# Edge types for the early value groups fetched in one block into reused weight storage, with the low halves of the layer-0 table moved to GpSimd and the setup steps re-spaced

A Trainium2 kernel in raw Bass, reviewed for correctness before it was run.

## The reference

~~~python
import numpy as np
import jax
import jax.numpy as jnp
def _softmax(x, axis=-1):
    return jax.nn.softmax(x, axis=axis)
def _gelu(x):
    return jax.nn.gelu(x, approximate=True)
def _silu(x):
    return jax.nn.silu(x)
def _sigmoid(x):
    return jax.nn.sigmoid(x)
def _layernorm(x, axis=-1, eps=1e-05):
    m = jnp.mean(x, axis=axis, keepdims=True)
    v = jnp.var(x, axis=axis, keepdims=True)
    return (x - m) / jnp.sqrt(v + eps)
def _scatter_add(tgt, idx, src, axis=0):
    return tgt.at[idx].add(src)
def _segment_sum(src, seg, n):
    return jax.ops.segment_sum(src, seg, n)
kernel_name = 'mk_gnn_preln_d2_gnn_r8_6b447d'
def setup_inputs(seed: int=0):
    np.random.seed(seed)
    _w = jnp.asarray
    def _rec_inputs():
        import jax
        import jax.numpy as jnp
        _gk = jax.random.key(seed)
        x = -6.415e-05 + 1 * jax.random.normal(jax.random.fold_in(_gk, 1), (1250, 512), jnp.float32)
        src = jax.random.randint(jax.random.fold_in(_gk, 2), (40000,), 0, 1250, jnp.int32)
        dst = jnp.minimum((1250 * jax.random.uniform(jax.random.fold_in(_gk, 3), (40000,)) ** 2.0).astype(jnp.int32), 9999)
        _o = jnp.argsort(dst, stable=True)
        src = src[_o]
        dst = dst[_o]
        edge_type_32 = jax.random.randint(jax.random.fold_in(_gk, 13), (40000,), 0, 32, jnp.int32)
        edge_weight1 = jax.random.uniform(jax.random.fold_in(_gk, 14), (40000, 1), jnp.float32, 0.0, 0.999996)
        return (x, src, dst, edge_type_32, edge_weight1)
    x, src, dst, edge_type_32, edge_weight1 = _rec_inputs()
    def _L0_gnn_setup():
        import jax, jax.numpy as jnp
        import numpy as np
        N_NODES = 2500
        N_EDGES = 40000
        IN_FEAT = 512
        OUT_FEAT = 512
        NUM_RELS = 32
        NUM_BASES = 8
        key = jax.random.key(seed)
        ks = jax.random.split(key, 8)
        x = jax.random.normal(ks[0], (N_NODES, IN_FEAT), dtype=jnp.float32)
        bases = jax.random.normal(ks[1], (NUM_BASES, IN_FEAT, OUT_FEAT), dtype=jnp.float32) * (1.0 / np.sqrt(IN_FEAT))
        w_comp = jax.random.normal(ks[2], (NUM_RELS, NUM_BASES), dtype=jnp.float32) * (1.0 / np.sqrt(NUM_BASES))
        h_bias = jnp.zeros((OUT_FEAT,), dtype=jnp.float32)
        norm = jax.random.uniform(ks[3], (N_EDGES, 1), dtype=jnp.float32)
        src = jax.random.randint(ks[4], (N_EDGES,), 0, N_NODES, dtype=jnp.int32)
        dst = jax.random.randint(ks[5], (N_EDGES,), 0, N_NODES, dtype=jnp.int32)
        etype = jnp.sort(jax.random.randint(ks[6], (N_EDGES,), 0, NUM_RELS, dtype=jnp.int32))
        return {'x': x, 'bases': bases, 'w_comp': w_comp, 'h_bias': h_bias, 'norm': norm, 'src': src, 'dst': dst, 'etype': etype}
    _L0_gnn_all = _L0_gnn_setup()
    _L0_gnn_in = {k: v for k, v in _L0_gnn_all.items() if k in ('bases', 'w_comp', 'h_bias')}
    del _L0_gnn_all
    def _L1_gnn_setup():
        import jax, jax.numpy as jnp
        import numpy as np
        N_NODES = 6250
        N_EDGES = 50000
        IN_DIM = 512
        OUT_DIM = 512
        key = jax.random.key(seed)
        k1, k2, k3, k4 = jax.random.split(key, 4)
        x = jax.random.normal(k1, (N_NODES, IN_DIM), dtype=jnp.float32)
        edge_index = jax.random.randint(k2, (2, N_EDGES), 0, N_NODES, dtype=jnp.int64)
        W = jax.random.normal(k3, (OUT_DIM, IN_DIM), dtype=jnp.float32) / np.sqrt(IN_DIM)
        b = jax.random.normal(k4, (OUT_DIM,), dtype=jnp.float32) * 0.01
        return {'x': x, 'edge_index': edge_index, 'W': W, 'b': b}
    _L1_gnn_all = _L1_gnn_setup()
    _L1_gnn_in = {k: v for k, v in _L1_gnn_all.items() if k in ('W', 'b')}
    del _L1_gnn_all
    return {'x': x, 'src': src, 'dst': dst, 'edge_type_32': edge_type_32, 'edge_weight1': edge_weight1, 'L0_gnn_bases': _L0_gnn_in['bases'], 'L0_gnn_w_comp': _L0_gnn_in['w_comp'], 'L0_gnn_h_bias': _L0_gnn_in['h_bias'], 'L1_gnn_W': _L1_gnn_in['W'], 'L1_gnn_b': _L1_gnn_in['b']}
def reference(x, src, dst, edge_type_32, edge_weight1, L0_gnn_bases, L0_gnn_w_comp, L0_gnn_h_bias, L1_gnn_W, L1_gnn_b):
    import jax
    import jax.numpy as jnp
    def _L0_gnn_ref(x, bases, w_comp, h_bias, norm, src, dst, etype):
        import jax, jax.numpy as jnp
        import numpy as np
        N_NODES = 2500
        N_EDGES = 40000
        IN_FEAT = 512
        OUT_FEAT = 512
        NUM_RELS = 32
        NUM_BASES = 8
        n_nodes = x.shape[0]
        weight = jnp.einsum('rb,bio->rio', w_comp, bases)
        h_rel = jnp.einsum('ni,rio->rno', x, weight)
        msg = h_rel[etype, src] * norm
        out = jax.ops.segment_sum(msg, dst, num_segments=n_nodes)
        out = out + h_bias
        return out
    def _L1_gnn_ref(x, edge_index, W, b):
        import jax, jax.numpy as jnp
        import numpy as np
        N_NODES = 6250
        N_EDGES = 50000
        IN_DIM = 512
        OUT_DIM = 512
        n = x.shape[0]
        loops = jnp.arange(n, dtype=edge_index.dtype)
        row = jnp.concatenate([edge_index[0], loops])
        col = jnp.concatenate([edge_index[1], loops])
        deg = jax.ops.segment_sum(jnp.ones(row.shape[0], dtype=x.dtype), row, num_segments=n)
        dis = jax.lax.rsqrt(deg)
        norm = dis[row] * dis[col]
        h = x @ W.T + b
        out = jax.ops.segment_sum(norm[:, None] * h[row], col, num_segments=n)
        return jax.nn.relu(out)
    edge_index = jnp.stack([src, dst])
    h = jnp.maximum(_layernorm(x, axis=-1), 0.0)
    x = x + _L0_gnn_ref(h, L0_gnn_bases, L0_gnn_w_comp, L0_gnn_h_bias, edge_weight1, src, dst, edge_type_32)
    h = jnp.maximum(_layernorm(x, axis=-1), 0.0)
    x = x + _L1_gnn_ref(h, edge_index, L1_gnn_W, L1_gnn_b)
    return x
_drawn_inputs = setup_inputs
def setup_inputs(seed=0):
    import zlib
    import numpy as np
    out = dict(_drawn_inputs(seed))
    spreads = {'L0_gnn_h_bias': (0.0, 0.269)}
    factors = {'L1_gnn_b': 8.0}
    for name, (base, spread) in spreads.items():
        noise = np.random.default_rng([zlib.crc32(name.encode()), seed]).standard_normal(out[name].shape)
        drawn = base * np.exp(spread * noise) if base else spread * noise
        out[name] = jnp.asarray(drawn.astype(out[name].dtype))
    for name, factor in factors.items():
        out[name] = (out[name] * factor).astype(out[name].dtype)
    return out
~~~

## The kernel before

This version passed the check below.

Parts that the change does not touch are left out, as marked.

~~~python
import concourse.bass as bass
from concourse import mybir
from contextlib import ExitStack
import math
def gnn_kernel(nc, x, src, dst, etype, ew, bases, w_comp, h_bias, W1, b1, out):
    f32, bf16, f16 = mybir.dt.float32, mybir.dt.bfloat16, mybir.dt.float16
    i32, u32, u16 = mybir.dt.int32, mybir.dt.uint32, mybir.dt.uint16
    ALU = mybir.AluOpType
    ACT = mybir.ActivationFunctionType
    AX = mybir.AxisListType
    P = 128
    N, D = x.shape
    E = src.shape[0]
    R, NB = w_comp.shape
    FT = D // P
    NT = -(-N // P)
    XROWS = [min(P, N - P * i) for i in range(NT)]
    EP, EC = 125, E // 125
    assert EP * EC == E
    ECUT = [(0, 112), (112, EP)]
    PAD_DST = float(1 << 20)
    EPS = 1e-5
    HUP = 2.0 ** 11
    ZDOWN = 2.0 ** -27
    FAC = 4096.0
    TN = 64
    HA = NT // 2
    NTI = 2 * NT
    PORDER = [5, 4, 6, 9, 3, 7, 2, 8, 1, 0]
    PAIR = [(2 * p, NTI - 1 - 2 * p) for p in range(NT)]
    PAIR_OF = [t // 2 if t % 2 == 0 else (NTI - 1 - t) // 2 for t in range(NTI)]
    TORDER = [t for p in PORDER for t in sorted(PAIR[p])]
    TROWS = [min(TN, N - TN * t) for t in range(NTI)]
    ROWS = [TN + TROWS[b] for a, b in PAIR]
    assert all(TROWS[a] == TN for a, b in PAIR)
    COL = [0] * NT
    for n, i in enumerate(sorted(range(NT), key=lambda i: -ROWS[i])):
# ... lines 38 to 45 left out
    SLOTS = [-(-int(E * share(i) + 2.0 * math.sqrt(E * share(i) * (1 - share(i)))) // P) for i in TORDER]
    WIN = [min(TN, 3 + math.ceil(1.2 * P * 2 * math.sqrt(N * min(TN * (i + 1), N)) / E)) for i in TORDER]
    S0 = [sum(SLOTS[:r]) for r in range(NTI)]
    SL = sum(SLOTS)
    LAST = [S0[r] + SLOTS[r] - 1 for r in range(NTI)]
    TILE_AT = [r for r in range(NTI) for _ in range(SLOTS[r])]
    C0 = -(-SL // P)
    SLP = C0 * P
    REP = 14
    WMAX = max(WIN)
    UN = 8
    ROW = 2 * D + P
    BQ = 4
    BATCHES = [(s, min(BQ, S0[r] + SLOTS[r] - s), r) for r in range(NTI) for s in range(S0[r], S0[r] + SLOTS[r], BQ)]
    BATCH_AT = [n for n, (s, k, r) in enumerate(BATCHES) for _ in range(k)]
    SRING = 3
    WPACK, WBITS, WLOAD = 4, 6, 6
    assert TN <= 1 << WBITS
    VB = 8
    VN = SLP // VB
    NVAL = -(-SL // VB)
    VEARLY = 3
    FOUR = P // R
    SPG = VB // FOUR
    TRING = 3
    SLV = NVAL * VB
    rec_d = nc.dram_tensor("edge_records", [E + P, 4], f32, kind="Internal").ap()
    tab0_d = nc.dram_tensor("rows_layer0", [N, ROW], f16, kind="Internal").ap()
    xbase_d = nc.dram_tensor("x_base", [N, D], f32, kind="Internal").ap()
    x1_d = nc.dram_tensor("x_layer1", [N, D], f32, kind="Internal").ap()
    types_d = nc.dram_tensor("types_by_slot", [SLP, P], bf16, kind="Internal").ap()
    cext_d = nc.dram_tensor("counts_any_order", [2, P, NT * N], f16, kind="Internal").ap()
    ctx = ExitStack()
    with ctx:
        def sb(name, shape, dt):
            return ctx.enter_context(nc.sbuf_tensor(name, shape, dt))
        def sem(name):
            return ctx.enter_context(nc.semaphore(name))
        room_b = sb("room_b", [P, (NB + 2) * FT * D], f32)
        base_in = room_b[:, :].rearrange("p (n f o) -> p n f o", f=FT, o=D)
        base_hl = room_b[:, 0:NB * FT * D].bitcast(f16).rearrange("p (n s f o) -> p n s f o", s=2, f=FT, o=D)
# ... lines 87 to 93 left out
        C = room_c[:, :].bitcast(f16).rearrange("p (a d) -> p a d", a=NT)
        u_t = sb("u_t", [P, NT, D], f32)
        w1t = sb("w1t", [P, 2, FT, D], f16)
        b1_t = sb("b1_t", [P, D], f32)
        hb_t = sb("hb_t", [P, D], f32)
# ... lines 99 to 106 left out
        wtT = sb("wtT", [P, SLV], f32)
        types = sb("types", [P, TRING, SPG * P], bf16)
        slots = sb("slots", [1, SLP // WPACK], i32)
        sel = sb("sel", [P, SRING, BQ, NB * WMAX], f32)
        sel_parts = sel[:, :, :, :].rearrange("p r k c -> p (r k c)").bitcast(f16).rearrange(
            "p (r k c n) -> p r k c n", r=SRING, k=BQ, n=2)
        oh_ad = sb("oh_ad", [P, SRING, BQ, HA * WMAX], bf16)
        oh_t = sb("oh_t", [P, 2, VB // 4, P], bf16)
        val_f = sb("val_f", [P, 2, VB, NB], f32)
        c_i = sb("c_i", [P, 2, HA * TN], i32)
        wparts = sb("wparts", [P, 3, 4 * NB], bf16)
        rel = sb("rel", [P, 1], f32)
        ident = sb("ident", [P, P], f32)
        ident_b = ident[:, :].bitcast(bf16).rearrange("p (c k) -> p c k", k=2)[:, :, 1]
        ones = sb("ones", [P, P], f32)
        ones_b = ones[:, :].bitcast(bf16).rearrange("p (c k) -> p c k", k=2)[:, :, 1]
        iota_n = sb("iota_n", [P, HA * WMAX + 1], f32)[:, :]
        assert HA * WMAX >= TN
        masks = sb("masks", [P, 2, BQ, WMAX], bf16)
        column = sb("column", [P, 4], f32)
# ... lines 127 to 135 left out
        SQ_EW, SQ_WC, SQ_W, SQ_B, SQ_BASE, NSQ = 0, 1, 2, 3, 4, 4 + NB
# ... lines 137 to 140 left out
        SC_V, SC_W, SC_U, SC_BASE, NSC = range(5)
# ... lines 142 to 147 left out
        def carve(words, at=0):
            state = [at]
            def take(dt, n):
                a = state[0]
                state[0] += n if dt in (f32, i32, u32) else -(-n // 2)
                assert state[0] <= words.shape[1], (state[0], words.shape)
                return words[:, a:state[0]].bitcast(dt)
            return take
# ... lines 156 to 158 left out
        TZ = 5
        table_z = take_z(f16, TZ * 2 * D).rearrange("p (t s d) -> p t s d", s=2, d=D)
        table_c = take_c(f16, (NT - TZ) * 2 * D).rearrange("p (t s d) -> p t s d", s=2, d=D)
        oh_lt = take_c(bf16, NTI * EC)[0:EP, :].rearrange("p (r c) -> p r c", c=EC)
        past = take_c(f32, 4)
        t_i = take_z(i32, EC)[0:EP, :]
        ga = take_z(bf16, EC)[0:EP, :]
        iota_i = take_z(i32, P)
        part_i = take_z(i32, 1)
        blk_i = take_z(i32, 1)
        ident_fac = take_z(bf16, 2 * P).rearrange("p (s c) -> p s c", s=2)
        blk, wc, wbm = take_z(f32, 1), take_z(f32, NB), take_z(f32, 4)
        wblk = take_z(f32, 4 * NB).rearrange("p (t b) -> p t b", b=NB)
        take_w = carve(w1t[:, :, :, :].rearrange("p s f o -> p (s f o)").bitcast(f32))
        padr = take_w(f32, C0 * P * 4).rearrange("p (c e k) -> p c e k", c=C0, k=4)
        start_v, base_v, win_v, d_base, d_win, a_v, d_v, cnt_v = (take_w(f32, NTI) for _ in range(8))
        steps = take_w(f32, C0 * NTI).rearrange("p (c r) -> p c r", c=C0)
        prod = take_w(f32, C0 * NTI).rearrange("p (c r) -> p c r", c=C0)
        v3, base_p, win_p, off_f, w_f, bw_f, low_f = (take_w(f32, C0) for _ in range(7))
        offs = take_w(u32, C0)
        iota_f = take_w(f32, P)
        take_h = carve(x1_t[:, :, :].rearrange("p k d -> p (k d)"))
        e_src, e_dst, e_typ = (take_h(i32, EC)[0:EP, :] for _ in range(3))
        take_h2 = carve(h_t[:, :])
        e_wt = take_h2(f32, EC)[0:EP, :]
        typ16 = take_h2(bf16, C0 * P).rearrange("p (c e) -> p c e", c=C0)
        take_h3 = carve(hT_t[:, :, :, :].rearrange("p s f n -> p (s f n)").bitcast(f32))
        e_nxt = take_h3(i32, EC)[0:EP, :]
        viol_s = take_h3(f32, 1)[0:EP, :]
        b_row = sel[:, :, :, :].rearrange("p r k c -> p (r k c)")[0:1, 0:D]
        squares = val[:, :, :].rearrange("p t b -> p (t b)")
        junk = squares[:, SLV * NB - FT * D // 2:].bitcast(bf16)
        take_v = carve(squares[:, 0:SLV * NB - FT * D // 2], VEARLY * VB * NB)
        side_f, tile_f = take_v(f32, SLV), take_v(f32, SLV)
        tile_s = take_v(u32, SLV)
# ... lines 194 to 196 left out
        gap_max = take_g(f32, SL)[0:1, :]
        assert all(TROWS[i] == TN for i in TORDER[:-1])
        rec = rec_w[0:EP, :].rearrange("p (c k) -> p c k", k=4)
        NSAME = SL - REP
        row_f, same, pack_f = rec_w[0:1, 0:SLP], rec_w[0:1, SLP:3 * SLP], rec_w[0:1, 3 * SLP:3 * SLP + SLP // WPACK]
        hops = same[:, NSAME:NSAME + SL + 1]
        bad = same[:, 2 * SLP - 1:]
        assert NSAME + SL + 1 < 2 * SLP
        take_g = carve(gath_flat.bitcast(f32), 5 * ROW // 2)
        win_c, valid, dloc_f, code_f = (take_g(f32, SLV) for _ in range(4))
        have, ok3 = take_g(f32, 1), take_g(f32, 3)
        ok = take_g(f32, 1)
        PS = ctx.enter_context(nc.psum_tensor("PS", [P, 8, D], f32))
        CB, PB, MB, PB2 = 4, 5, 6, 7
        PBANK = [(PB, PB2)[q % 2] for q in range(NT)]
        def table_of(i):
            return table_z[0:XROWS[i], i, :, :] if i < TZ else table_c[0:XROWS[i], i - TZ, :, :]
        def zbank(f):
            return PS[:, f, :].rearrange("p (b n) -> p b n", n=TN)
        NV = 20
        LOWS, BEARLY = 7, 5
        STEPS = [[] for _ in range(SL + NV)]
        PROD = [[] for _ in range(SL + NV)]
        NM = 3 * NB * FT
        SQ_SETUP, SC_AT, BS_AT, WT_AT = BEARLY, 7, 10, 38
        for r in range(NTI):
            STEPS[LAST[r]].append(("flush", r))
            STEPS[LAST[r] + (3 if r + 1 < NTI else 1)].append(("own", r))
        for n in range(NB):
            STEPS[BS_AT + 3 * n].append(("bsplit", n))
        for n in range(SQ_SETUP, NB):
            STEPS[n - SQ_SETUP].append(("sqb", n))
        STEPS[NB - SQ_SETUP].append(("sqw", 0))
        STEPS[SC_AT].append(("largest", 0))
        STEPS[SC_AT + 1].append(("scale", 0))
        for f in range(FT):
            STEPS[WT_AT + f].append(("wt", f))
        for v in range(VEARLY, NVAL):
            STEPS[VB * v - 23].append(("types", v))
            STEPS[VB * v - 18].append(("look", v))
        STEPS[SL + 1].append(("deg", 0))
        def place_products():
            GATHER, LAND, FREE, READY, RESERVE, FIRST = 5.8, 12.0, 14.0, 15.0, 14, 26
            def edge_units(s):
                return 12 * (NB * WIN[TILE_AT[s]] / D + 0.02) + 0.4
            t_pe = t_g = 0.0
            t_done, t_free, t_ready, t_last = [], 0.0, {}, 0.0
            extra = [0.0] * (SL + NV)
            q = m = 0
            ends = {}
            for s in range(SL):
                r = TILE_AT[s]
                t_g = max(t_g, t_done[s - UN] + 2.0 if s >= UN else 0.0) + GATHER
                t_pe = max(t_pe, t_g + LAND, t_free if s == S0[r] else 0.0) + edge_units(s)
                t_done.append(t_pe)
                if s == LAST[r]:
                    t_free = t_pe + FREE
                    if r % 2:
                        t_ready[r // 2] = t_pe + READY
                t_pe += extra[s]
                if s + 1 == SL:
                    break
                until = max(t_g, t_done[s + 1 - UN] + 2.0 if s + 1 >= UN else 0.0) + GATHER + LAND
                if s == LAST[r]:
                    until = max(until, t_free)
                while q < NT - 1 and q in t_ready and (q or s >= FIRST):
                    due = LAST[2 * q + 4] - 3 if q + 2 < NT else SL
                    stops = sum(s < x < due for x in LAST)
                    left = NM - m - (RESERVE if q == NT - 2 else 0)
                    have = left + NM * sum(k in t_ready for k in range(q + 1, NT - 1))
                    must = 0 if s == LAST[r] else max(0, -(-(left - RESERVE * stops) // max(1, due - s - stops)))
                    if due - s <= 1:
                        must = left
                    begin = t_pe
                    if m == 0:
                        begin = max(begin, t_ready[q])
                        if begin > t_pe + 1.0 and must == 0 and s != LAST[r]:
                            break
                    n = min(left, max(0, int(until - begin + 0.5)))
                    if s != LAST[r]:
                        n = min(n, max(0, have - RESERVE), 6 if q < NT - 2 else -(-left // (due - s)))
                    n = min(left, max(n, must))
                    if n <= 0:
                        break
                    PROD[s].append((q, m, m + n))
                    t_pe = begin + n
                    m += n
# ... lines 284 to 293 left out
            while q < NT:
                n = min(24, NM - m)
                PROD[at].append((q, m, m + n))
                m += n
                if m == NM:
# ... lines 299 to 303 left out
        for q in range(NT):
            at = ends[q] + (0 if any(p == q + 1 for p, _, _ in PROD[ends[q]]) else 1)
            gap = 7 if at < SL - 14 else 1
            STEPS[at].append(("x1", q))
            if q + 1 < NT:
                STEPS[min(at + gap, SL + NV - 3)].append(("turn", q))
                STEPS[min(at + 2 * gap, SL + NV - 2)].append(("proj", q))
        for q in range(NT - 1):
            done = [s for s, ss in enumerate(STEPS) if ("proj", q) in ss][0]
            STEPS[max(SL + 2 + q // 3, done)].append(("usplit", q))
        VEND = max(s for s, ss in enumerate(STEPS) if ss or PROD[s]) + 1
        SHARED = []
        for v in range(VEARLY):
            SHARED += [("look", v)]
        for ss in STEPS:
            SHARED += [k for k in ss if k[0] in ("look", "turn", "proj", "wt", "largest", "scale")]
        SHARED += [("turn", NT - 1), ("proj", NT - 1)]
# ... lines 321 to 342 left out
        s_slotmm = sem("s_slotmm")
        s_tr = sem("s_tr")
        s_have = sem("s_have")
        s_gap = sem("s_gap")
# ... lines 347 to 353 left out
        s_sqd = [sem("s_sqd0"), sem("s_sqd1")]
        s_sqall = [sem("s_sqall0"), sem("s_sqall1")]
        s_sqread = sem("s_sqread")
        s_scaled = sem("s_scaled")
        s_wparts = sem("s_wparts")
        s_stat0 = sem("s_stat0")
        s_sd0 = sem("s_sd0")
        s_nmr0 = sem("s_nmr0")
        s_h0 = sem("s_h0")
        s_h0hi = sem("s_h0hi")
        s_h0lo = sem("s_h0lo")
        s_h0lo_pool = sem("s_h0lo_pool")
        s_tab0 = sem("s_tab0")
        s_typd = sem("s_typd")
        s_types = [sem(f"s_types{k}") for k in range(TRING)]
        s_oht = sem("s_oht")
        s_look = sem("s_look")
        s_vsum = sem("s_vsum")
        s_valf = sem("s_valf")
        s_valhi = sem("s_valhi")
        s_val = sem("s_val")
        s_gathered = [sem(f"s_gathered{k}") for k in range(UN)]
        s_used = sem("s_used")
        s_mask = sem("s_mask")
        s_sel = sem("s_sel")
        s_hi = sem("s_hi")
        s_lo = sem("s_lo")
        s_ci = sem("s_ci")
        s_cand = sem("s_cand")
        s_cst = sem("s_cst")
        s_own = sem("s_own")
# ... lines 385 to 437 left out
        def shared_free(eng, use):
            n = SHARED.index(use)
            kind, k = SHARED[n - 1] if n else ("first", 0)
            if kind == "look":
                eng.wait_ge(s_vsum, k + 1)
            elif kind == "turn":
                eng.wait_ge(s_hlo, k + 1)
            elif kind == "proj":
                eng.wait_ge(s_ub, k + 1)
            elif kind == "wt":
                eng.wait_ge(s_wlo, k + 1)
            elif kind == "largest":
                eng.wait_ge(s_sqd[1], 1)
            else:
                eng.wait_ge(s_sqread, 1 if kind == "first" else 2)
        UHOME = {PORDER[q]: (zt_words[0][:, D * q:D * (q + 1)] if q < 8 else
# ... lines 454 to 481 left out
        FBANK = [(0, 1, 2, 3, 4, 5, 6, 7)[j % 8] for j in range(NT)]
        BEGUN = 5
        @block.sync
        def _(sp):
# ... lines 486 to 491 left out
            def load_base(n):
                sp.dma_start(base_in[:, n + 2, :, :], bases[n, :, :].rearrange("(f p) o -> p f o", p=P)).then_inc(s_bin[n], 16)
            sp.wait_ge(s_ident_fac, 4)
            for lo, hi, side in ((0, HA, 0), (HA, NT - 1, 1)):
                sp.dma_start(tab0_d[P * lo:P * hi, 2 * D:ROW].rearrange("(t p) c -> p t c", p=P).bitcast(bf16),
                             ident_fac[:, side, :].unsqueeze(1).to_broadcast([P, hi - lo, P])).then_inc(s_tab0, 16)
            sp.dma_start(tab0_d[P * (NT - 1):N, 2 * D:ROW].bitcast(bf16), ident_fac[0:XROWS[NT - 1], 1, :]).then_inc(s_tab0, 16)
            for i in range(NT):
                sp.wait_ge(s_xin[i], 16)
                sp.dma_start(xbase_d[P * i:P * i + XROWS[i], :], x_in[0:XROWS[i], i, :]).then_inc(s_xbase, 16)
            load_base(0)
            sp.wait_ge(s_padr, 16 * C0)
            for n in range(1, BEARLY):
                load_base(n)
            def load_types(v):
                if v >= TRING:
                    sp.wait_ge(s_oht, v - TRING + 1)
                for t in range(FOUR):
                    s = VB * v + SPG * t
                    sp.dma_start(types[R * t:R * (t + 1), v % TRING, :],
                                 types_d[s:s + SPG, :].rearrange("(p j) e -> p (j e)", p=1).to_broadcast([R, SPG * P])).then_inc(
                                     s_types[v % TRING], 16)
            sp.wait_ge(s_loc, 2 * C0)
            for c in range(C0):
                sp.dma_start(types_d[P * c:P * (c + 1), :], typ16[:, c, :]).then_inc(s_typd, 16)
            for i in range(NT):
                if i == 4:
                    sp.wait_ge(s_typd, 16 * C0)
                    load_types(0)
                if i < LOWS:
                    sp.wait_ge(s_h0lo_pool, i + 1)
                else:
                    sp.wait_ge(s_h0lo, i - LOWS + 1)
                sp.dma_start(tab0_d[P * i:P * i + XROWS[i], 0:2 * D],
                             table_of(i).rearrange("p s d -> p (s d)")).then_inc(s_tab0, 16)
            for v in range(1, TRING):
                load_types(v)
            for n in range(BEARLY, NB):
                load_base(n)
            sp.dma_start(hb_t[:, :], h_bias.rearrange("(p d) -> p d", p=1).to_broadcast([P, D])).then_inc(s_bias, 16)
            sp.dma_start(b1_t[:, :], b1.rearrange("(p d) -> p d", p=1).to_broadcast([P, D])).then_inc(s_bias, 16)
            sp.wait_ge(s_flag, 1)
            any_order = sp.value_load(flag[0:1, 0:1], min_val=0, max_val=1)
            with sp.If(any_order > 0):
                sp.wait_ge(s_xbase, 16 * NT)
                sp.wait_ge(s_any_xi, 1)
                for i in range(NT):
                    for d, n, p in halves(i):
                        sp.dma_start(x_row[p:p + n, :], x[d:d + n, :]).then_inc(s_any_out, 16)
                    sp.wait_ge(s_any_out, 32 * (2 * i + 1))
                    sp.wait_ge(s_any_fin, i + 1)
                    for d, n, p in halves(i):
                        sp.dma_start(xbase_d[d:d + n, :], any_x[p:p + n, i, :]).then_inc(s_any_out, 16)
                    sp.wait_ge(s_any_out, 32 * (2 * i + 2))
                for k in range(2 * NT):
                    sp.wait_ge(s_any_fin, NT + k + 1)
                    sp.dma_start(cext_d[k % 2, :, N * (k // 2):N * (k // 2 + 1)], any_stage).then_inc(s_any_out, 16)
                    sp.wait_ge(s_any_out, 64 * NT + 16 * (k + 1))
            def load_x(q):
                for d, n, p in halves(PORDER[q]):
                    sp.dma_start(x1_t[p:p + n, q % 2, :], xbase_d[d:d + n, :]).then_inc(s_xb[q % 2], 16)
            sp.wait_ge(s_tab0, 16 * (NT + 3))
            sp.dma_start(w_in, W1.rearrange("(c p) i -> p c i", p=P)).then_inc(s_win, 16)
            sp.wait_ge(s_xbase, 16 * NT)
            for v in range(TRING, TRING + VEARLY):
                load_types(v)
            load_x(0)
            load_x(1)
            def keep_x1(q):
                sp.wait_ge(s_x1, q + 1)
                for d, n, p in halves(PORDER[q]):
                    sp.dma_start(x1_d[d:d + n, :], x1_t[p:p + n, q % 2, :]).then_inc(s_x1_out[q % 2], 16)
                if q + 2 < NT:
                    sp.wait_ge(s_x1_out[q % 2], 32 * (q // 2 + 1))
                    sp.wait_ge(s_stat1, q + 1)
                    sp.wait_ge(s_h1, q + 1)
                    load_x(q + 2)
            for s in range(VEND):
                for kind, k in STEPS[s]:
                    if kind == "types" and TRING + VEARLY <= k + TRING < NVAL:
                        load_types(k + TRING)
                    elif kind == "x1" and k < NT - 1:
                        keep_x1(k)
            for k in range(2):
                sp.wait_ge(s_x1_out[k], 32 * len(range(k, NT - 1, 2)))
            for q in range(NT - 1):
                i = PORDER[q]
                sp.wait_ge(s_uev, q + 1)
                for d, n, p in halves(i):
                    sp.dma_start(u_t[p:p + n, i, :], x1_d[d:d + n, :]).then_inc(s_back[i], 16)
            sp.wait_ge(s_prod, NT)
            with sp.If(any_order > 0):
                for k in range(2):
                    sp.dma_start(cext[:, k, :, :].rearrange("p a d -> p (a d)"), cext_d[k, :, :]).then_inc(s_cext, 16)
            for i in range(NT):
# ... lines 587 to 591 left out
        def _(pool):
# ... lines 593 to 613 left out
            pool.wait_ge(s_offs, 1)
            for c in range(C0):
                pool.indirect_dma_start(
                    out=padr[:, c, :, :].rearrange("p e k -> p (e k)"), out_offset=None, in_=rec_d[:, :],
                    in_offset=bass.IndirectOffsetOnAxis(ap=offs[:, c:c + 1], axis=0)).then_inc(s_padr, 16)
            for i in range(LOWS):
                pool.wait_ge(s_h0hi, i + 1)
                t = table_of(i)
# ... lines 622 to 649 left out
        def _(act):
# ... lines 651 to 689 left out
            def val_hi(v):
                act.wait_ge(s_valf, v + 1)
                a.copy(val_parts[:, VB * v:VB * (v + 1), :, 1].rearrange("p (t j) b -> p j t b", j=SPG),
                       val_f[:, v % 2, :, :].rearrange("p (j t) b -> p j t b", j=SPG)).then_inc(s_valhi, 1)
            def clear(bank, done):
                a.copy(PS[:, bank, :], zeros[:, 0:1].to_broadcast([P, D])).then_inc(done, 1)
            def squares_of(n):
                if n < NB:
# ... lines 698 to 747 left out
            def split_w(f):
                act.wait_ge(s_wtr, f + 1)
                a.activation(w1t[:, 0, f, :], PS[:, MB, :], ACT.Copy, scale=scale[:, SC_W:SC_W + 1]).then_inc(s_whi, 1)
            def normalise(q):
                r = ROWS[PORDER[q]]
# ... lines 753 to 803 left out
        def _(dve):
# ... lines 805 to 822 left out
            for s in range(2):
                for h in range(2):
                    there = slice(TN * h, TN * (h + 1))
                    v.tensor_scalar(ident_fac[there, s, :], iota_f[there, :], part_f[there, :], 1.0 if s == h else FAC,
                                    ALU.is_equal, ALU.mult).then_inc(s_ident_fac, 1)
            v.tensor_scalar(iota_n, iota_f[:, 0:HA * WMAX + 1], 1.0, None, ALU.add)
# ... lines 829 to 833 left out
            dve.wait_ge(s_iota, 4)
            for c in range(C0):
                last = v.tensor_scalar(v3[:, c:c + 1], part_f[:, :], float(P * c), None, ALU.add)
            link(last)
            link(v.tensor_tensor(steps, v3.unsqueeze(2).to_broadcast([P, C0, NTI]),
                                 start_v.unsqueeze(1).to_broadcast([P, C0, NTI]), ALU.is_ge))
            link(v.tensor_tensor(prod, steps, d_base.unsqueeze(1).to_broadcast([P, C0, NTI]), ALU.mult))
            link(v.reduce_sum(base_p, prod, AX.X))
            link(v.tensor_tensor(prod, steps, d_win.unsqueeze(1).to_broadcast([P, C0, NTI]), ALU.mult))
            link(v.reduce_sum(win_p, prod, AX.X))
            def moments0(i):
# ... lines 845 to 854 left out
            link(v.tensor_tensor(d_v[:, 1:NTI], a_v[:, 1:NTI], a_v[:, 0:NTI - 1], ALU.subtract))
            link(v.tensor_tensor(prod, steps, d_v.unsqueeze(1).to_broadcast([P, C0, NTI]), ALU.mult))
            link(v.reduce_sum(off_f, prod, AX.X))
            link(v.scalar_tensor_tensor(off_f, v3, float(P), off_f, ALU.mult, ALU.add))
# ... lines 859 to 871 left out
            link(v.tensor_copy(blk, blk_i))
            dve.wait_ge(s_padr, 16 * C0)
            v.tensor_copy(low_f, padr[:, :, 0, 1])
            link(v.tensor_tensor(w_f, padr[:, :, 0, 1], base_p, ALU.subtract))
# ... lines 876 to 878 left out
            link(v.tensor_tensor(bw_f, base_p, w_f, ALU.add))
            for c in range(C0):
                v.tensor_scalar(padr[:, c, :, 1], padr[:, c, :, 1], bw_f[:, c:c + 1], None, ALU.subtract).then_inc(s_loc, 1)
            for c in range(C0):
                v.tensor_copy(typ16[:, c, :], padr[:, c, :, 2]).then_inc(s_loc, 1)
            def low(i):
# ... lines 885 to 898 left out
            v.reduce_sum(viol_s, viol, AX.X)
            link(v.scalar_tensor_tensor(rel[:, :], blk, -float(R), part_f[:, :], ALU.mult, ALU.add))
            link(v.tensor_scalar(wbm, iota_f[:, 0:4], blk, None, ALU.is_equal))
            link(v.tensor_tensor(wblk, wc.unsqueeze(1).to_broadcast([P, 4, NB]),
                                 wbm.unsqueeze(2).to_broadcast([P, 4, NB]), ALU.mult))
            for s in range(3):
                part = wparts[:, s, :].rearrange("p (t b) -> p t b", b=NB)
# ... lines 906 to 913 left out
            for k in reversed(range(WPACK - 1)):
                there = pack_f if k else slots[0:1, :]
                link(v.scalar_tensor_tensor(there, pack_f, float(1 << WBITS), begins[:, :, k], ALU.mult, ALU.add))
            link(v.tensor_copy(row_f, PS[0:1, PB, 0:SLP]))
            v.tensor_tensor(same[:, 0:NSAME], row_f[:, REP:SL], row_f[:, 0:NSAME], ALU.is_equal)
            dve.wait_ge(s_tr, 1)
            link(v.tensor_copy(dloc_f, PS[:, 1, 0:SLV]))
            link(v.tensor_tensor(valid, dloc_f, win_c, ALU.is_lt))
            link(v.reduce_sum(have, valid[:, 0:SL], AX.X))
            v.tensor_scalar(have, have, -float(E) / P, None, ALU.add).then_inc(s_have, 1)
            dve.wait_ge(s_tr, 2)
            v.tensor_copy(srcs[:, :], PS[:, 2, 0:SLV]).then_inc(s_srcs, 1)
            begin = PS[0:1, CB, 0:SL + 1]
# ... lines 927 to 941 left out
            HH = 1.001 * D
            columns_read(0)
            link(v.tensor_scalar(sq_max[:, :], sq_all[:, SQ_EW:SQ_EW + 1], sq_all[:, SQ_WC:SQ_WC + 1], None, ALU.mult))
            dve.wait_ge(s_tr, 3)
            v.tensor_copy(wtT[:, :], PS[:, 3, 0:SLV])
            link(v.tensor_tensor(bound[:, SC_V:SC_V + 1], sq_max[:, :], sq_max[:, :], ALU.mult))
            dve.wait_ge(s_okmm, 1)
            link(v.tensor_scalar(ok3, PS[:, 0, 0:3], 0.0, None, ALU.is_equal))
            link(v.tensor_reduce(ok, ok3, AX.X, ALU.min))
            v.tensor_scalar(flag[0:1, :], ok[0:1, :], -1.0, 1.0, ALU.mult, ALU.add).then_inc(s_flag, 1)
            for i in range(LOWS, NT):
                low(i)
            powers(SC_V, SC_V + 1)
            link(v.tensor_scalar(wtT[:, :], wtT[:, :], scale[:, SC_V:SC_V + 1], None, ALU.mult))
            def one_hot_types(k):
                dve.wait_ge(s_types[k % TRING], 16 * FOUR * (k // TRING + 1))
                if k >= 2:
                    dve.wait_ge(s_look, k - 1)
                v.tensor_scalar(oh_t[:, k % 2, :, :].rearrange("p j e -> p (j e)"), types[:, k % TRING, :], rel[:, :], None,
                                ALU.is_equal).then_inc(s_oht, 1)
            def values_full(k):
                dve.wait_ge(s_look, k + 1)
                if k >= 2:
                    dve.wait_ge(s_val, k - 1)
                v.reduce_sum(val_f[:, k % 2, :, :].rearrange("p (j t) b -> p j (t b)", t=4),
                             PS[:, MB, 0:3 * VB * NB].rearrange("p (j s c) -> p j c s", s=3, c=4 * NB), AX.X).then_inc(s_vsum, 1)
                dve.wait_ge(s_vsum, k + 1)
                full = val_f[:, k % 2, :, :].rearrange("p (j t) b -> p j t b", j=SPG)
                v.tensor_tensor(full, full, wtT[:, VB * k:VB * (k + 1)].rearrange("p (t j) -> p j t", j=SPG).unsqueeze(3).to_broadcast(
                    [P, SPG, FOUR, NB]), ALU.mult).then_inc(s_valf, 1)
            def values_low(k):
                hi, lo = (val_parts[:, VB * k:VB * (k + 1), :, s].rearrange("p (t j) b -> p j t b", j=SPG) for s in (1, 0))
                dve.wait_ge(s_valhi, k + 1)
                v.tensor_tensor(lo, val_f[:, k % 2, :, :].rearrange("p (j t) b -> p j t b", j=SPG), hi,
                                ALU.subtract).then_inc(s_val, 1)
            one_hot_types(0)
# ... lines 978 to 999 left out
            def select(n):
                s, k, r = BATCHES[n]
                w = WIN[r]
                there = n % SRING
                if n >= SRING:
                    before = BATCHES[n - SRING]
                    dve.wait_ge(s_used, before[0] + before[1])
                mask = masks[:, n % 2, 0:k, 0:w]
                if n >= 2:
                    dve.wait_ge(s_sel, n - 1)
                v.tensor_tensor(mask, iota_n[:, 0:w].unsqueeze(1).to_broadcast([P, k, w]),
                                dloc[:, s:s + k].unsqueeze(2).to_broadcast([P, k, w]), ALU.is_equal).then_inc(s_mask, 1)
                v.tensor_tensor(oh_ad[:, there, 0:k, 0:HA * w],
                                iota_n[:, 0:HA * w].unsqueeze(1).to_broadcast([P, k, HA * w]),
                                code[:, s:s + k].unsqueeze(2).to_broadcast([P, k, HA * w]), ALU.is_equal)
                dve.wait_ge(s_mask, n + 1)
                v.tensor_tensor(sel[:, there, 0:k, 0:NB * w].rearrange("p k (b d) -> p k b d", b=NB),
                                mask.unsqueeze(2).to_broadcast([P, k, NB, w]),
                                val[:, s:s + k, :].unsqueeze(3).to_broadcast([P, k, NB, w]), ALU.mult).then_inc(s_sel, 1)
            sent = 0
            while sent < SRING:
                s, k, r = BATCHES[sent]
                dve.wait_ge(s_val, (s + k - 1) // VB + 1)
                select(sent)
                sent += 1
            dve.wait_ge(s_flag, 1)
            any_order = dve.value_load(flag[0:1, 0:1], min_val=0, max_val=1)
            with dve.If(any_order > 0):
                for h in range(2):
                    v.tensor_scalar(any_own[:, h:h + 1], part_f[:, :], 1.0 - TN * h, None, ALU.add)
                dve.wait_ge(s_tab0, 16 * (NT + 3))
                dve.wait_ge(s_val, VEARLY)
                v.memset(any_c, 0)
                v.memset(any_x[:, :, :], 0.0).then_inc(s_any_m, 1)
                dve.wait_ge(s_any_m, 1)
                with dve.Fori(0, EC) as j:
# ... lines 1036 to 1046 left out
                    for i in range(NT):
                        for h, t in enumerate(PAIR[i]):
                            there, k = slice(TN * h, TN * (h + 1)), COL[i] // P
                            v.tensor_scalar(any_s[:, i, there], iota_f[0:EP, 0:TN], float(TN * t), any_srcf, ALU.add, ALU.is_equal)
                            last = v.tensor_scalar(any_d[:, k, there], iota_f[0:EP, 0:TN], float(TN * t), any_dstf, ALU.add,
                                                   ALU.is_equal)
                    last.then_inc(s_any_v, 1)
                    dve.wait_ge(s_any_v, j * 8 + 8)
                    for h in range(2):
                        if h:
                            dve.wait_ge(s_any_z, j * 2 + 1)
                        v.scalar_tensor_tensor(
                            any_sel, iota_n[0:EP, 0:TN].unsqueeze(1).to_broadcast([EP, NB, TN]), any_own[0:EP, h:h + 1],
                            any_val.unsqueeze(2).to_broadcast([EP, NB, TN]), ALU.is_equal, ALU.mult).then_inc(s_any_sel, 1)
                    for i in range(NT):
                        r = ROWS[i]
# ... lines 1063 to 1174 left out
            for s in range(VEND):
                while (sent < len(BATCHES) and BATCHES[sent][0] <= s + 8
                       and (sent < SRING or sum(BATCHES[sent - SRING][0:2]) - 1 <= s)):
                    dve.wait_ge(s_val, min(NVAL, (BATCHES[sent][0] + BATCHES[sent][1] - 1) // VB + 1))
                    select(sent)
                    sent += 1
# ... lines 1181 to 1219 left out
        def _(pe):
# ... lines 1221 to 1233 left out
            columns_of(0)
            pe.wait_ge(s_loc, 2 * C0)
            for c in range(C0):
                mm(PS[0:1, CB, P * c:P * (c + 1)], w_f[:, c:c + 1], ident[:, :], start=True, stop=True)
                last = mm(PS[0:1, PB, P * c:P * (c + 1)], low_f[:, c:c + 1], ident[:, :], start=True, stop=True)
            last.then_inc(s_slotmm, 1)
            for bank, field in ((1, 1), (2, 0), (3, 3)):
                for c in range(C0):
                    last = tr(PS[:, bank, P * c:P * (c + 1)], padr[:, c, :, field], ident[:, :])
                last.then_inc(s_tr, 1)
            largest(0)
            pe.wait_ge(s_have, 2)
# ... lines 1246 to 1453 left out
_INS = ['x', 'src', 'dst', 'edge_type_32', 'edge_weight1', 'L0_gnn_bases', 'L0_gnn_w_comp', 'L0_gnn_h_bias',
        'L1_gnn_W', 'L1_gnn_b']
def kernel(**inputs):
# ... lines 1457 to 1462 left out
    for name in _INS:
        a = _np.ascontiguousarray(inputs[name])
        arrays[f"in_{name}_dram"] = a
        args.append(nc.dram_tensor(f"in_{name}_dram", a.shape, _mybir.dt.from_np(a.dtype), kind="ExternalInput").ap())
    shape = inputs["x"].shape
    args.append(nc.dram_tensor("out_0_dram", shape, _mybir.dt.float32, kind="ExternalOutput").ap())
# ... lines 1469 to 1472 left out
~~~

## The change

The change shortens the start of the edge phase. Types for value groups 1 to 7 now arrive in four broadcast DMAs into `types_a`, which borrows the part of `w1t` that held `padr`. The three-slot `types` ring therefore serves only group 0 and the groups from `TAHEAD` on. All ten low halves of the layer-0 table go to GpSimd (`LOWS = NT`), which frees the Vector engine. The squares, scale, base-split, W-transpose and first-product steps are moved later so that they spread over the new timeline and the borrowed storage is free before W is written.

~~~diff
--- before.py
+++ after.py
@@ -67,8 +67,9 @@
     VEARLY = 3
     FOUR = P // R
     SPG = VB // FOUR
     TRING = 3
+    TAHEAD = 8
     SLV = NVAL * VB
     rec_d = nc.dram_tensor("edge_records", [E + P, 4], f32, kind="Internal").ap()
     tab0_d = nc.dram_tensor("rows_layer0", [N, ROW], f16, kind="Internal").ap()
     xbase_d = nc.dram_tensor("x_base", [N, D], f32, kind="Internal").ap()
@@ -170,8 +171,11 @@
         blk, wc, wbm = take_z(f32, 1), take_z(f32, NB), take_z(f32, 4)
         wblk = take_z(f32, 4 * NB).rearrange("p (t b) -> p t b", b=NB)
         take_w = carve(w1t[:, :, :, :].rearrange("p s f o -> p (s f o)").bitcast(f32))
         padr = take_w(f32, C0 * P * 4).rearrange("p (c e k) -> p c e k", c=C0, k=4)
+        types_a = w1t[:, :, :, :].rearrange("p s f o -> p (s f o)")[:, 0:(TAHEAD - 1) * SPG * P].bitcast(bf16).rearrange(
+            "p (v e) -> p v e", v=TAHEAD - 1)
+        assert (TAHEAD - 1) * SPG * P <= 2 * C0 * P * 4
         start_v, base_v, win_v, d_base, d_win, a_v, d_v, cnt_v = (take_w(f32, NTI) for _ in range(8))
         steps = take_w(f32, C0 * NTI).rearrange("p (c r) -> p c r", c=C0)
         prod = take_w(f32, C0 * NTI).rearrange("p (c r) -> p c r", c=C0)
         v3, base_p, win_p, off_f, w_f, bw_f, low_f = (take_w(f32, C0) for _ in range(7))
@@ -213,21 +217,22 @@
             return table_z[0:XROWS[i], i, :, :] if i < TZ else table_c[0:XROWS[i], i - TZ, :, :]
         def zbank(f):
             return PS[:, f, :].rearrange("p (b n) -> p b n", n=TN)
         NV = 20
-        LOWS, BEARLY = 7, 5
+        LOWS, BEARLY = NT, 5
         STEPS = [[] for _ in range(SL + NV)]
         PROD = [[] for _ in range(SL + NV)]
         NM = 3 * NB * FT
-        SQ_SETUP, SC_AT, BS_AT, WT_AT = BEARLY, 7, 10, 38
+        SQ_SETUP, SC_AT, BS_AT, WT_AT = BEARLY, 17, 19, 44
+        SQ_AT = [0, 3, 8, 15]
         for r in range(NTI):
             STEPS[LAST[r]].append(("flush", r))
             STEPS[LAST[r] + (3 if r + 1 < NTI else 1)].append(("own", r))
         for n in range(NB):
             STEPS[BS_AT + 3 * n].append(("bsplit", n))
         for n in range(SQ_SETUP, NB):
-            STEPS[n - SQ_SETUP].append(("sqb", n))
-        STEPS[NB - SQ_SETUP].append(("sqw", 0))
+            STEPS[SQ_AT[n - SQ_SETUP]].append(("sqb", n))
+        STEPS[SQ_AT[NB - SQ_SETUP]].append(("sqw", 0))
         STEPS[SC_AT].append(("largest", 0))
         STEPS[SC_AT + 1].append(("scale", 0))
         for f in range(FT):
             STEPS[WT_AT + f].append(("wt", f))
@@ -235,9 +240,9 @@
             STEPS[VB * v - 23].append(("types", v))
             STEPS[VB * v - 18].append(("look", v))
         STEPS[SL + 1].append(("deg", 0))
         def place_products():
-            GATHER, LAND, FREE, READY, RESERVE, FIRST = 5.8, 12.0, 14.0, 15.0, 14, 26
+            GATHER, LAND, FREE, READY, RESERVE, FIRST = 5.8, 12.0, 14.0, 15.0, 14, 30
             def edge_units(s):
                 return 12 * (NB * WIN[TILE_AT[s]] / D + 0.02) + 0.4
             t_pe = t_g = 0.0
             t_done, t_free, t_ready, t_last = [], 0.0, {}, 0.0
@@ -365,8 +370,9 @@
         s_h0lo_pool = sem("s_h0lo_pool")
         s_tab0 = sem("s_tab0")
         s_typd = sem("s_typd")
         s_types = [sem(f"s_types{k}") for k in range(TRING)]
+        s_types_a = sem("s_types_a")
         s_oht = sem("s_oht")
         s_look = sem("s_look")
         s_vsum = sem("s_vsum")
         s_valf = sem("s_valf")
@@ -503,9 +509,9 @@
             sp.wait_ge(s_padr, 16 * C0)
             for n in range(1, BEARLY):
                 load_base(n)
             def load_types(v):
-                if v >= TRING:
+                if v - TRING >= TAHEAD:
                     sp.wait_ge(s_oht, v - TRING + 1)
                 for t in range(FOUR):
                     s = VB * v + SPG * t
                     sp.dma_start(types[R * t:R * (t + 1), v % TRING, :],
@@ -523,10 +529,14 @@
                 else:
                     sp.wait_ge(s_h0lo, i - LOWS + 1)
                 sp.dma_start(tab0_d[P * i:P * i + XROWS[i], 0:2 * D],
                              table_of(i).rearrange("p s d -> p (s d)")).then_inc(s_tab0, 16)
-            for v in range(1, TRING):
-                load_types(v)
+            sp.wait_ge(s_tr, 3)
+            for t in range(FOUR):
+                s = VB + SPG * t
+                sp.dma_start(types_a[R * t:R * (t + 1), :, :],
+                             types_d[VB:VB * TAHEAD, :].rearrange("(v s) e -> v s e", s=VB)[:, SPG * t:SPG * (t + 1), :].rearrange(
+                                 "v s e -> v (s e)").unsqueeze(0).to_broadcast([R, TAHEAD - 1, SPG * P])).then_inc(s_types_a, 16)
             for n in range(BEARLY, NB):
                 load_base(n)
             sp.dma_start(hb_t[:, :], h_bias.rearrange("(p d) -> p d", p=1).to_broadcast([P, D])).then_inc(s_bias, 16)
             sp.dma_start(b1_t[:, :], b1.rearrange("(p d) -> p d", p=1).to_broadcast([P, D])).then_inc(s_bias, 16)
@@ -552,9 +562,9 @@
                     sp.dma_start(x1_t[p:p + n, q % 2, :], xbase_d[d:d + n, :]).then_inc(s_xb[q % 2], 16)
             sp.wait_ge(s_tab0, 16 * (NT + 3))
             sp.dma_start(w_in, W1.rearrange("(c p) i -> p c i", p=P)).then_inc(s_win, 16)
             sp.wait_ge(s_xbase, 16 * NT)
-            for v in range(TRING, TRING + VEARLY):
+            for v in range(TAHEAD, TAHEAD + TRING):
                 load_types(v)
             load_x(0)
             load_x(1)
             def keep_x1(q):
@@ -567,9 +577,9 @@
                     sp.wait_ge(s_h1, q + 1)
                     load_x(q + 2)
             for s in range(VEND):
                 for kind, k in STEPS[s]:
-                    if kind == "types" and TRING + VEARLY <= k + TRING < NVAL:
+                    if kind == "types" and TAHEAD + TRING <= k + TRING < NVAL:
                         load_types(k + TRING)
                     elif kind == "x1" and k < NT - 1:
                         keep_x1(k)
             for k in range(2):
@@ -953,12 +963,21 @@
                 low(i)
             powers(SC_V, SC_V + 1)
             link(v.tensor_scalar(wtT[:, :], wtT[:, :], scale[:, SC_V:SC_V + 1], None, ALU.mult))
             def one_hot_types(k):
-                dve.wait_ge(s_types[k % TRING], 16 * FOUR * (k // TRING + 1))
+                if k == 0:
+                    dve.wait_ge(s_types[0], 16 * FOUR)
+                    there = types[:, 0, :]
+                elif k < TAHEAD:
+                    dve.wait_ge(s_types_a, 16 * FOUR)
+                    there = types_a[:, k - 1, :]
+                else:
+                    dve.wait_ge(s_types[k % TRING], 16 * FOUR * (len(range(k % TRING, k + 1, TRING)) - len([
+                        j for j in range(1, TAHEAD) if j % TRING == k % TRING])))
+                    there = types[:, k % TRING, :]
                 if k >= 2:
                     dve.wait_ge(s_look, k - 1)
-                v.tensor_scalar(oh_t[:, k % 2, :, :].rearrange("p j e -> p (j e)"), types[:, k % TRING, :], rel[:, :], None,
+                v.tensor_scalar(oh_t[:, k % 2, :, :].rearrange("p j e -> p (j e)"), there, rel[:, :], None,
                                 ALU.is_equal).then_inc(s_oht, 1)
             def values_full(k):
                 dve.wait_ge(s_look, k + 1)
                 if k >= 2:
~~~

## The check

The check is the build for the chip, then a run in the instruction-level simulator with its race detector on. The run must end, and the outputs must be finite and agree with the reference within bounds. The ways it can end:

A. it passes
B. a data race: two accesses to the same memory (SBUF, PSUM or DRAM) that nothing orders, a PSUM bank conflict among them
C. a semaphore race: a wait that different increments can meet, or an increment or clear that is not ordered with a wait and can change what the wait sees
D. deadlock or hang: instructions wait on each other for ever, whether the build finds the cycle, the simulator stops, or the run times out
E. NaN or inf turns up in an output or on the way
F. wrong values: finite, but they differ from the reference by more than the check allows
G. a read of memory that was never written or still holds another tile's data, or an access out of bounds
H. the build refuses the kernel: no space, an operand or instruction that the hardware rules do not allow, or a check of the builder such as low-precision accumulation
I. the chip stops the program with an error

## The review, before the run

Sizes: NT = 10, C0 = 3, VB = 8, FOUR = 4, SPG = 2, TRING = 3, TAHEAD = 8.

**The `types` ring, the riskiest part.** `load_types(0)` fills slot 0 and `one_hot_types(0)` reads it through `there = types[:, 0, :]`. Groups 1 to 7 bypass the ring. The next ring loads are `for v in range(TAHEAD, TAHEAD + TRING)`, that is v = 8, 9, 10, into slots 2, 0, 1. Slots 2 and 1 are fresh. Slot 0 is not, because v = 9 overwrites group 0's types.

The guard is now `if v - TRING >= TAHEAD`. For v = 9 this is 6 >= 8, so there is no wait. The old guard made v = 3, the previous second user of slot 0, wait for `s_oht >= 1`.

Something else would have to order the v = 9 write after the Vector read. Before it, the sync engine waits on `s_ident_fac`, `s_xin`, `s_padr`, `s_loc`, `s_typd`, `s_h0lo_pool`, `s_tr`, `s_flag`, `s_tab0` and `s_xbase`.
- `s_flag` is the latest of these raised by the Vector engine. It is raised before `powers`, the `wtT` scaling and `one_hot_types(0)`, so it does not cover the read.
- `s_tab0` and `s_xbase` count DMAs that never depend on `s_oht`.
- The `sp.If` body is skipped on sorted edges.

So the DMA write of `types[:, 0, :]` and the Vector read of it are unordered. In time the read probably comes first, because the table stores finish late, so the values may well be right. Nothing enforces it.

The same gap has a side effect. Load 9 also increments `s_types[0]` without being ordered after the wait for 64. The write happens before its completion increment, so the memory access should be reported first.

**Ring counts.** For k = 8 the wait is 64*(3-2) = 64, for k = 9 it is 64*(4-2) = 128, for k = 10 it is 64, and for k = 11 it is 128. All match the loads. From v = 11 the guard waits for `s_oht >= 9`, which is correct. The step loop covers k + 3 >= 11 with no gap or repeat.

**`types_a` over `padr`.** It uses 7*256 = 1792 of `padr`'s 3072 half-words. Visible Vector readers of `padr` finish before the last `s_loc`. The PE transposes finish before `sp.wait_ge(s_tr, 3)`. `types_d` is complete through `s_typd`. Safe.

**`types_a` against the W split.** `split_w` writes `w1t[:, 0, f, :]` over it. Group 7's one-hot is at step 33, its look at step 38, and wt 0 at step 44. The preceding user of the shared bank is look 7, so PE waits for `s_vsum >= 8`. That implies the one-hot of group 7 is done, and ACT then waits for `s_wtr`. Safe; the old step 38 would not have given this.

**DMA shape.** The source is [7, 2, 128], merged to [7, 256] and broadcast to [32, 7, 256]. Destination and contents match what `load_types(v)` delivered.

**`LOWS = NT`.** The Vector loop becomes empty and sync waits only on `s_h0lo_pool`. Tiles 0 to 6 already used this path.

**Schedule.** Squares at 0, 3, 8 and 15 precede largest at 17 and scale at 18. Base splits run from 19 to 40. Products start at 30 with at most six per ordinary step, which stays behind the splits if they run basis by basis; that ordering is in lines not shown. `junk` overlaps values only from about group 26, long after step 15.

**Numerics.** The arithmetic is unchanged, and no new read of unwritten memory appears.

Least trust: the missing `s_oht` wait for v = 9 in `load_types`.

A 0.11, B 0.63, C 0.15, D 0.04, E 0.01, F 0.02, G 0.02, H 0.02, I 0.00

Forecast: B

## The result

The version failed with a data race.

~~~text
RaceCondition: Single-core race (core 0)
WRITE(types) without proper synchronization with prior op READ(types) which is DVE instruction #138, but this WRITE is only synchronized with DVE instructions through #128. The current op is SDMA packets on HWDGE queue of SP (qSPDynamicHW) engines 0,1,2,3,4,5,6,7,8,9,10,11,12,13,14,15 (#63 on engine 0).
Prior Instruction I-2903 : DVE TensorScalarPtr wait:S[s_types0]>=64 out=[dt.bfloat16@oh_t_set:[[512, 128], [1, 256]]] in=[dt.bfloat16@types_set:[[768, 128], [1, 256]], dt.float32@rel_set:[[1, 128], [1, 1]]] op0=AluOpType.is_equal reverse0=False op1=AluOpType.bypass reverse1=False apply_transpose=False is_tensor_scalar_addr=False is_scalar_tensor_tensor=False is_tensor_tensor_scan=False negate_second_output=False  update:S[s_oht]++1
Current Instruction I-288 :  SP DMACopy out=[dt.bfloat16@types_set:[[768, 32], [1, 256]]] in=[dt.bfloat16@types_by_slot_set+9216:[[0, 32], [1, 256]]] queue=qSPDynamicHW mode=Copy oob_is_err=True cce_op=AluOpType.bypass single_packet=False ant_dge_precooked=True  update:S[s_types0]+=16
~~~

## The repair

A later version passed the same check. Against the failing version:

~~~diff
--- before.py
+++ after.py
@@ -216,25 +216,25 @@
         def table_of(i):
             return table_z[0:XROWS[i], i, :, :] if i < TZ else table_c[0:XROWS[i], i - TZ, :, :]
         def zbank(f):
             return PS[:, f, :].rearrange("p (b n) -> p b n", n=TN)
         NV = 20
         LOWS, BEARLY = NT, 5
         STEPS = [[] for _ in range(SL + NV)]
         PROD = [[] for _ in range(SL + NV)]
         NM = 3 * NB * FT
-        SQ_SETUP, SC_AT, BS_AT, WT_AT = BEARLY, 17, 19, 44
-        SQ_AT = [0, 3, 8, 15]
+        SQ_SETUP, SC_AT, BS_AT, WT_AT = BEARLY, 15, 17, 42
+        SQ_AT = [0, 3, 8, 13]
         for r in range(NTI):
             STEPS[LAST[r]].append(("flush", r))
             STEPS[LAST[r] + (3 if r + 1 < NTI else 1)].append(("own", r))
         for n in range(NB):
-            STEPS[BS_AT + 3 * n].append(("bsplit", n))
+            STEPS[BS_AT + 5 * n // 2].append(("bsplit", n))
         for n in range(SQ_SETUP, NB):
             STEPS[SQ_AT[n - SQ_SETUP]].append(("sqb", n))
         STEPS[SQ_AT[NB - SQ_SETUP]].append(("sqw", 0))
         STEPS[SC_AT].append(("largest", 0))
         STEPS[SC_AT + 1].append(("scale", 0))
         for f in range(FT):
             STEPS[WT_AT + f].append(("wt", f))
         for v in range(VEARLY, NVAL):
             STEPS[VB * v - 23].append(("types", v))
@@ -504,20 +504,20 @@
             sp.dma_start(tab0_d[P * (NT - 1):N, 2 * D:ROW].bitcast(bf16), ident_fac[0:XROWS[NT - 1], 1, :]).then_inc(s_tab0, 16)
             for i in range(NT):
                 sp.wait_ge(s_xin[i], 16)
                 sp.dma_start(xbase_d[P * i:P * i + XROWS[i], :], x_in[0:XROWS[i], i, :]).then_inc(s_xbase, 16)
             load_base(0)
             sp.wait_ge(s_padr, 16 * C0)
             for n in range(1, BEARLY):
                 load_base(n)
             def load_types(v):
-                if v - TRING >= TAHEAD:
-                    sp.wait_ge(s_oht, v - TRING + 1)
+                if v:
+                    sp.wait_ge(s_oht, v - TRING + 1 if v >= TAHEAD + TRING else 1)
                 for t in range(FOUR):
                     s = VB * v + SPG * t
                     sp.dma_start(types[R * t:R * (t + 1), v % TRING, :],
                                  types_d[s:s + SPG, :].rearrange("(p j) e -> p (j e)", p=1).to_broadcast([R, SPG * P])).then_inc(
                                      s_types[v % TRING], 16)
             sp.wait_ge(s_loc, 2 * C0)
             for c in range(C0):
                 sp.dma_start(types_d[P * c:P * (c + 1), :], typ16[:, c, :]).then_inc(s_typd, 16)
             for i in range(NT):
~~~

## Which parts matter

Each of these was run through the same check:

- only the part of the repair at lines 225 to 226 (from `SQ_SETUP, SC_AT, BS_AT, WT_AT = BEARLY, 17, 19, 44`) of the failing version: failed with a data race, as before
- only the part of the repair at lines 231 to 231 (from `STEPS[BS_AT + 3 * n].append(("bsplit", n))`) of the failing version: failed with a data race, as before
- only the part of the repair at lines 513 to 514 (from `if v - TRING >= TAHEAD:`) of the failing version: deadlocked ("DeadlockException: Deadlock detected! / simulate(): machine quiescent with 13 timeline(s) still parked — deadlock: /   core 0 I-22916: parked on SemWait { wait: SyncWait { sync_type: semaphore, id: 188, ant_name: Some("s_lo"), wait_mode: sem_ge_imm, wait_value: Some(9), wait_reg: None }, receive_overhead_ns: 12 }")
- the repair without its part at lines 225 to 226 (from `SQ_SETUP, SC_AT, BS_AT, WT_AT = BEARLY, 17, 19, 44`) of the failing version: passed the check
- the repair without its part at lines 231 to 231 (from `STEPS[BS_AT + 3 * n].append(("bsplit", n))`) of the failing version: deadlocked ("DeadlockException: Deadlock detected! / simulate(): machine quiescent with 12 timeline(s) still parked — deadlock: /   core 0 I-22916: parked on SemWait { wait: SyncWait { sync_type: semaphore, id: 188, ant_name: Some("s_lo"), wait_mode: sem_ge_imm, wait_value: Some(9), wait_reg: None }, receive_overhead_ns: 12 }")
- the repair without its part at lines 513 to 514 (from `if v - TRING >= TAHEAD:`) of the failing version: failed with a data race, as before

## Why

**The fault.** `load_types` decides its wait with `if v - TRING >= TAHEAD:`. That test assumes every load up to `TAHEAD + TRING - 1` = 10 goes into an unused ring slot. Group 0 still uses the ring, in slot 0, through `load_types(0)` and `there = types[:, 0, :]`. The first ring loads after it are 8, 9 and 10, into slots 2, 0 and 1. Load 9 therefore overwrites group 0's types, and 9 - 3 = 6 is less than 8, so it waits for nothing.

The message confirms the trip. The DMA's source offset is 9216 elements in `types_by_slot`. A row has 128 elements, so the DMA starts at row 72 = `VB * 9`, with t = 0. It writes 32 partitions and updates `s_types0`. The prior read waits for `s_types0` >= 64, which is `one_hot_types(0)`.

The sync engine's earlier waits reach DVE #128 only, and the read is #138. Of the waits visible before load 9, `sp.wait_ge(s_flag, 1)` looks like the last one that the Vector engine raises, and it precedes the one-hot in DVE order. The report does not say which instruction #128 is. In the version before, load 3 was the second user of slot 0 and waited for `s_oht` >= 1.

**The repair of the race.** `if v:` with `sp.wait_ge(s_oht, v - TRING + 1 if v >= TAHEAD + TRING else 1)` makes loads 8, 9 and 10 wait for the first one-hot. This is a cure: the `s_oht` increment comes from the very instruction that reads slot 0. That instruction also waited for all 64 of load 0's increments, so load 9's writes and increments now come after load 0 has landed. From v = 11 the wait is v - 2, as before. The repair without these lines raced as before, and so did each schedule edit alone.

**A second fault behind it.** With only the `load_types` lines repaired, the run deadlocked on `s_lo` with wait value 9. The failing version's run ended at the race, so it could not show this. Among the parts of the repair, the line that decides it is `STEPS[BS_AT + 3 * n].append(("bsplit", n))`. The repair without the change to that line deadlocked, and the repair without the `SC_AT`/`BS_AT`/`SQ_AT` change passed. The last base split (n = 7) falls at:

- step 40 with only `load_types` repaired: deadlock;
- step 38 with the full repair except the spacing line: deadlock;
- step 36 with the full repair except the `BS_AT` line: passed;
- step 34 with the full repair: passed.

So `STEPS[BS_AT + 5 * n // 2]` cures the deadlock under this check. The `SC_AT`, `BS_AT`, `WT_AT` and `SQ_AT` values are not needed to pass. The smallest passing set shown is the `load_types` lines plus the spacing line.

**Not settled.** The engine code that raises and awaits `s_lo`, and the order of the products, are left out. The waiter I-22916 is not tied to an engine, so the cycle cannot be placed in code order. If `share(i)` is the expected share of 1250·u² per tile, the first three slot counts are 13, 12 and 13, and `LAST[2]` is 37. Both deadlocking runs put a split after that flush and both passing runs put all splits before it. This is consistent with something at or before the flush step needing a split that comes after it, but no run shows it. Whether load 9 ever lands before the read in time is not shown either.

## On a chip

The race is a real hazard on a chip: if load 9 lands before or during `one_hot_types(0)`, group 0 is built wholly or partly from group 9's edge types and the output is silently wrong. The Trainium skill's page "Trainium Architecture — The Big Picture" says that engines run independently and that unsynchronised access to the same memory is a real hazard, and the code has no semaphore between the two. How often the timing would allow it is not shown.

## The review in hindsight

The review was right about the first failure. The deciding step was to list who uses each ring slot after groups 1 to 7 leave the ring: "Slot 0 is not, because v = 9 overwrites group 0's types", followed by "For v = 9 this is 6 >= 8, so there is no wait". It then went through the earlier sync waits visible on the page. The report confirms the load, the slot and the reader.

There is one real flaw. The schedule was all but cleared with "Products start at 30 with at most six per ordinary step, which stays behind the splits if they run basis by basis", and D was given 0.04. The engine code that raises and awaits `s_lo` was left out, so the cycle could not be proven from the page. The visible lines did show that the margin had shrunk. The last split stood at 10 + 21 = 31 against `FIRST` = 26 before, and at 19 + 21 = 40 against 30 after. The cap of six also does not apply at flush steps, because it sits under `if s != LAST[r]:`. A second fault lay in the schedule, hidden behind the race.

## What to carry to other kernels

When some trips of a ring are moved to another buffer, list the remaining users of each slot again and derive each reuse wait from the previous user of that slot, not from a trip-number threshold. A trip left behind in the ring, here group 0, still needs a wait that covers its reader. When producer and consumer steps are re-spaced in a static schedule, recount the gap between the last producer step and the first consumer step, including steps that escape a cap. This check stopped at its first failure, so a repaired race can uncover a deadlock from the same change.
